# A change to a kernel

A Trainium2 kernel in raw Bass. Each change is traced through the code before it is run; then its result is given, and at the end why.

## The inputs

From the reference program:

~~~python
kernel_name = 'mk_seq_preln_d1_jaxref_r4_11a00e'
~~~

The reference program's inputs, by name, type and shape:

~~~text
L0_attn_x: float32 [2, 2048, 1024]
L0_attn_Wq_d: float32 [1024, 12]
L0_attn_bq_d: float32 [12]
L0_attn_W_qk: float32 [12, 128]
L0_attn_b_qk: float32 [128]
L0_attn_Wkv_d: float32 [1024, 4]
L0_attn_bkv_d: float32 [4]
L0_attn_Wv_u: float32 [4, 1024]
L0_attn_bv_u: float32 [1024]
L0_attn_Wo: float32 [1024, 1024]
L0_attn_bo: float32 [1024]
L0_ffn_lora_A: float32 [8, 16, 1024]
L0_ffn_lora_B: float32 [8, 1024, 16]
L0_ffn_W: float32 [1024, 1024]
L0_ffn_bias: float32 [1024]
L0_ffn_lora_weights: float32 [8]
~~~

## The kernel

This version passes the check below. Parts that the changes do not touch are left out, as marked.

~~~python
from contextlib import ExitStack
import concourse.bass as bass
from concourse import mybir
F32 = mybir.dt.float32
F32R = mybir.dt.float32r
BF16 = mybir.dt.bfloat16
I32 = mybir.dt.int32
ALU = mybir.AluOpType
ACT = mybir.ActivationFunctionType
AX = mybir.AxisListType
P = 128
N = 512
def build_block(nc, x, wq_d, bq_d, w_qk, b_qk, wkv_d, bkv_d, wv_u, bv_u, wo, bo,
                lora_a, lora_b, w_ffn, bias_ffn, lora_w, out):
    B, S, D = x.shape
    QL = wq_d.shape[1]
    L = wkv_d.shape[1]
    H = w_qk.shape[1] // L
    HD = wv_u.shape[1] // H
    NL, RANK = lora_a.shape[0], lora_a.shape[1]
    LORA_SCALE = 2.0
    EPS = 1e-5
    SCALE = L ** -0.5
    BOUND_LIMIT = 30.0
    T = B * S
    CHUNKS = T // N
    CB = S // N
    TT = N // P
    KT = S // P
    KB = D // P
    G4 = H // 4
    W5 = L + 1
    PROBS = 3
    PARTS = 3
    TILE = 32
    KEY_PART = (0, 0, 0, 1, 1, 2)
    QUERY_PART = (0, 1, 2, 0, 1, 0)
    BLOCKS = len(KEY_PART)
    KEYS = BLOCKS * W5
    QROW = 16
# ... lines 41 to 43 left out
    qd = nc.dram_tensor("q_parts", [H, KEYS, T], BF16, kind="Internal").ap()
    with ExitStack() as ctx:
        def sb(name, shape, dt):
            return ctx.enter_context(nc.sbuf_tensor(name, shape, dt))
        def sem(name):
            return ctx.enter_context(nc.semaphore(name))
        ps = ctx.enter_context(nc.psum_tensor("ps", [P, 8, N], F32))
# ... lines 51 to 59 left out
        bqk_sb = sb("bqk_sb", [P, 3], F32)
# ... lines 61 to 76 left out
        AREA = 2 * KB * D
# ... lines 78 to 80 left out
        q_f32 = area[:, 0:T]
# ... lines 82 to 85 left out
        CW = 3 * W5
# ... lines 87 to 93 left out
        q_parts = nc.alloc_sbuf_tensor_at("q_parts_sb", [P, 2, PARTS, N], BF16, offset=probs_at + 4 * 4 * N)
        part_f = sb("part_f", [P, 2, N], F32)
# ... lines 96 to 102 left out
        nw = sb("nw", [P, 2, 4, TT], F32)
# ... lines 104 to 111 left out
        x_tiles = [y, xt_b]
        xn_tiles = [xn, xn_b]
# ... lines 114 to 137 left out
        x_in = [[sem(f"x_in{half}_{t}") for t in range(TT)] for half in range(2)]
        norm_ready = sem("norm_ready")
        xn_ready = sem("xn_ready")
        t_ready = sem("t_ready")
        t_moved = sem("t_moved")
        down_done = sem("down_done")
        part_ready = sem("part_ready")
        spread_ps = sem("spread_ps")
        lat_ready = sem("lat_ready")
        q_ps = sem("q_ps")
        caug_ps = sem("caug_ps")
        caug_ready = sem("caug_ready")
        lat_split = sem("lat_split")
        q_read = sem("q_read")
        q_here = [sem("q_here0"), sem("q_here1")]
        q_split = sem("q_split")
        part_own = sem("part_own")
        q_stored = [sem("q_stored0"), sem("q_stored1")]
        abs_ready = sem("abs_ready")
        bound_w_ps = sem("bound_w_ps")
        bound_w_ready = sem("bound_w_ready")
        bound_ps = sem("bound_ps")
        shift_split = sem("shift_split")
        first_shift = sem("first_shift")
# ... lines 162 to 191 left out
        yb_ready = sem("yb_ready")
        out_done = [sem(f"out_done{t}") for t in range(TT)]
        block = ctx.enter_context(nc.Block())
        W_IN = 9 * 16
        LORA_IN = (6 + KB) * 16
        PAIRS = 2 * KT
        STEPS = G4 * KT
        BEHIND = 2
        UNITS = 2 * TT
        START = 2
        START_AT_2 = (t_moved, lat_ready, caug_ready, q_read, lat_split, caug_ps, q_ps, part_ready, spread_ps,
                      t_ready, ffn_moved, y_ready, proj_ready, o_back, ffn_ready)
        Q_STORES = 16 * BLOCKS
        Q_LOADS = 16 * 4
        SHIFTS = 16 * BLOCKS * (CHUNKS - 1)
        SHIFTS_0 = 16 * BLOCKS * (CB - 1)
        SCORE_SLOTS = 3
        SUMS, SHARED = 6, 7
        DENSE_AT = (4, 6, 8, 10, 12, 18, 20, 22, 24, 26)
        BURSTS = len(DENSE_AT) // 2
        BURST = -(-3 * KB // BURSTS)
        NEXT_AT = 14
        TILE_STEPS = DENSE_AT[-1] + 2
        TURN_BACK_AT = BEHIND + 3
        FIRST_AT = BEHIND + 5
        TILE_AT = [15, 15 + TILE_STEPS, 17 + 2 * TILE_STEPS, 17 + 3 * TILE_STEPS]
        TURN_AT = TILE_AT[2] - 2
        STORE_AT = [min(-(-(at + TILE_STEPS) // KT), G4 - 1) for at in TILE_AT]
        LOAD_AT = [min(g + 1, G4 - 1) for g in STORE_AT]
        PREP_LORA, PREP_VO, PREP_PART, PREP_BIAS, PREP_W = 2, 4, 6, 8, 10
        PREP_ALL = PREP_W + 4 * KB
        @block.sync
        def _(sp):
# ... lines 225 to 228 left out
            def first_tiles(half):
                for t in range(TT):
                    sp.dma_start(x_tiles[half][:, t, :], x_t[half * TT + t]).then_inc(x_in[half][t], 16)
            first_tiles(0)
            sp.dma_start(wkv_in, wkv_d.rearrange("(k p) n -> p k n", p=P)).then_inc(w_in, 16)
            sp.dma_start(wq_in, wq_d.rearrange("(k p) n -> p k n", p=P)).then_inc(w_in, 16)
            sp.wait_ge(wqk_zero, 2)
            for i in range(4):
                sp.dma_start(wqk_sb[32 * i + QROW:32 * i + QROW + QL, :], w_qk).then_inc(w_in, 16)
            sp.dma_start(bqk_sb[QROW:QROW + QL, 2:3], bq_d.rearrange("(p a) -> p a", a=1)).then_inc(w_in, 16)
            sp.dma_start(bkv_row, bkv_d.rearrange("(a n) -> a n", a=1)).then_inc(w_in, 16)
            sp.dma_start(bqk_sb[:, 0:1], b_qk.rearrange("(p a) -> p a", a=1)).then_inc(w_in, 16)
            first_tiles(1)
            sp.dma_start(bv_rows, bv_u.rearrange("(g p) -> g p", p=P)).then_inc(lora_in, 16)
            sp.dma_start(coef, lora_w.rearrange("(n a b) -> n a b", a=1, b=1).to_broadcast([NL, RANK, 1])
                         ).then_inc(lora_in, 16)
            sp.dma_start(attn_bias[:, :], bo.rearrange("(a n) -> a n", a=1).to_broadcast([P, D])).then_inc(lora_in, 16)
            sp.dma_start(ffn_bias[:, :], bias_ffn.rearrange("(a n) -> a n", a=1).to_broadcast([P, D])).then_inc(lora_in, 16)
            sp.dma_start(lora_a_sb[:, :], lora_a.rearrange("n r d -> (n r) d")).then_inc(lora_in, 16)
            def load_tiles(c, half):
                for t in range(TT):
                    sp.wait_ge(xn_ready, c * TT + t + 1)
                    sp.dma_start(x_tiles[half][:, t, :], x_t[(c + 2) * TT + t]).then_inc(x_in[half][t], 16)
            def store_q(c, slot):
                sp.wait_ge(q_split, c + 1)
                for i in range(BLOCKS):
                    sp.dma_start(qd[:, i * W5:i * W5 + L, bass.ds(c * N, N)], q_parts[:, slot, QUERY_PART[i], :]).then_inc(q_stored[slot], 16)
            for half in range(2):
                load_tiles(half, half)
            for i in range(1, CHUNKS // 2 - 1):
                for half in range(2):
                    load_tiles(i * 2 + half, half)
                    store_q(i * 2 + half - 2, half)
            def store_shifts(b):
                sp.wait_ge(shift_split, b + 1)
                for j in range(CB):
                    for i in range(BLOCKS):
                        sp.dma_start(qd[:, i * W5 + L, (b * CB + j) * N:(b * CB + j + 1) * N],
                                     shift_parts[32 * j:32 * j + H, QUERY_PART[i], :]
                                     ).then_inc(first_shift if b + j == 0 else shift_stored, 16)
            def load_q(c, g, slot, done):
                for h in range(4):
                    src = qd[bass.ds(g * 4 + h, 1), :, bass.ds(c * N, N)].rearrange("a r n -> (a r) n")
                    sp.dma_start(q_in[TILE * h:TILE * h + KEYS, slot, :], src).then_inc(done, 16)
            for c in (CHUNKS - 4, CHUNKS - 3):
                store_q(c, c % 2)
            store_shifts(0)
            sp.wait_ge(q_stored[0], Q_STORES * (CHUNKS // 2))
            sp.wait_ge(first_shift, BLOCKS * 16)
            load_q(0, 0, 0, q_loaded[0])
# ... lines 279 to 281 left out
            for slot in range(2):
                sp.wait_ge(q_stored[slot], Q_STORES * (1 + CHUNKS // 2))
            sp.wait_ge(shift_stored, SHIFTS)
            sp.wait_ge(tight_ok, 1)
            with sp.If(sp.value_load(tight[:, :], min_val=0, max_val=1) < 1):
                with sp.Fori(0, CHUNKS) as c:
# ... lines 288 to 292 left out
                    for i in range(BLOCKS):
                        sp.dma_start(qd[:, i * W5 + L, bass.ds(c * N, N)], shift_parts[0:H, QUERY_PART[i], :]).then_inc(m_stored, 16)
                    sp.wait_ge(m_stored, BLOCKS * 16)
                    sp.sem_inc(m_stored, -BLOCKS * 16)
                sp.wait_ge(q_loaded[0], Q_LOADS)
                load_q(0, 0, 0, m_reloaded)
            sp.wait_ge(t_ready, START + CHUNKS * KB)
            sp.dma_start(wv_in, wv_u).then_inc(lora_in, 16)
            for a in range(KB):
# ... lines 302 to 306 left out
            def load_w():
                for half in range(2):
                    sp.wait_ge(prep_ps, PREP_PART + half)
                    sp.dma_start(w_stage[half][:, :, :], w_ffn[half * 4 * P:(half + 1) * 4 * P, :]
                                 .rearrange("(a p) n -> p a n", p=P)).then_inc(stage_in[half], 16)
            def load_x(c, t, first):
                if first:
                    sp.wait_ge(prep_ps, PREP_W + 2 * KB - 1)
                else:
                    sp.wait_ge(out_done[t], c * 16)
                sp.dma_start(y[:, t, :], x_t[c * TT + t]).then_inc(x_back[t], 16)
            def store_out(p, t):
                sp.wait_ge(ffn_moved, START + (p * TT + t + 1) * 2)
                sp.dma_start(out_t[p * TT + t], y[:, t, :]).then_inc(out_done[t], 16)
# ... lines 321 to 346 left out
        def _(pool):
            pool.memset(wqk_sb[:, :], 0.0).then_inc(wqk_zero, 1)
            pool.memset(bqk_sb[:, 2:3], 0.0).then_inc(wqk_zero, 1)
            pool.memset(ident[:, :], 0.0).then_inc(pool_zero, 1)
            pool.wait_ge(pool_zero, 1)
            pool.affine_select(out=ident[:, :], in_=ident[:, :], compare_op=ALU.not_equal, fill=1.0, base=0,
                               pattern=[[-1, P]], channel_multiplier=1).then_inc(const_ok, 1)
            pool.memset(ones[:, :], 1.0).then_inc(const_ok, 1)
            pool.memset(w_down[:, :, :], 0.0).then_inc(const_ok, 1)
            pool.memset(spread[:, :], 0.0).then_inc(const_ok, 1)
            pool.memset(c_wide[:, :, :], 0.0).then_inc(zero_ok, 1)
            with pool.Fori(0, CHUNKS // 2) as i:
                for slot in range(2):
                    cols = bass.ds((i * 2 + slot) * N, N)
                    rest, parts = part_f[:, 1, :], q_parts[:, slot]
                    pool.wait_ge(q_here[slot], 2)
                    pool.sem_inc(q_here[slot], -2)
                    pool.tensor_tensor(rest, q_f32[:, cols], parts[:, 0, :], ALU.subtract).then_inc(part_own, 1)
                    pool.wait_ge(part_own, 1)
                    pool.tensor_copy(parts[:, 1, :], rest).then_inc(part_own, 1)
                    pool.wait_ge(part_own, 2)
                    pool.tensor_tensor(parts[:, 2, :], rest, parts[:, 1, :], ALU.subtract).then_inc(part_own, 1)
                    pool.wait_ge(part_own, 3)
                    pool.sem_inc(part_own, -3)
                    pool.sem_inc(q_split, 1)
            pool.wait_ge(prep_ok, PREP_W)
            with pool.Fori(0, CHUNKS) as c:
                for t in range(TT):
                    pool.wait_ge(x_back[t], (c + 1) * 16)
                    pool.tensor_tensor(y[:, t, :], y[:, t, :], attn_bias[:, :], ALU.add).then_inc(xb_ready, 1)
                for t in range(TT):
                    pool.wait_ge(xn_ready, (CHUNKS + c) * TT + t + 1)
                    pool.tensor_tensor(y[:, t, :], y[:, t, :], ffn_bias[:, :], ALU.add).then_inc(yb_ready, 1)
        @block.scalar
        def _(act):
            act.sem_inc(down_done, KB)
            def normalise(c, slot, t):
                if t == 0:
                    act.wait_ge(norm_ready, c + 1)
                nc.scalar.activation(xn_tiles[slot][:, t, :], x_tiles[slot][:, t, :], ACT.Identity,
                                     bias=nw[:, slot, 2, t:t + 1], scale=nw[:, slot, 3, t:t + 1]).then_inc(xn_ready, 1)
            def move_turned(c, kb):
                act.wait_ge(t_ready, START + c * KB + kb + 1)
                act.wait_ge(down_done, c * KB + kb + 1)
                nc.scalar.activation(x_turned[:, kb, :], ps[:, kb % 4, :], ACT.Copy).then_inc(t_moved, 1)
            def move_latents(c, slot):
                act.wait_ge(lat_split, START + c - 1)
                act.wait_ge(spread_ps, START + c + 1)
                nc.scalar.activation(lat[:, slot, :], ps[:, 5, :], ACT.Identity, bias=down_bias[:, 0:1]
                                     ).then_inc(lat_ready, 1)
            def move_products(c, slot, rounds):
                act.wait_ge(caug_ps, START + c + 1)
                nc.scalar.activation(c_wide[:, bass.ds(c * TT, TT), CW:CW + W5],
                                     ps[:, 6, :].rearrange("p (t m) -> p t m", t=TT)[:, :, 0:W5], ACT.Copy
                                     ).then_inc(caug_ready, 1)
                act.wait_ge(q_stored[slot], Q_STORES * (rounds + 1))
                act.wait_ge(q_ps, START + c + 1)
                nc.scalar.activation(q_parts[:, slot, 0, :], ps[:, 7, :], ACT.Identity, bias=bqk_sb[:, 1:2], scale=SCALE
                                     ).then_inc(q_here[slot], 1)
                nc.scalar.activation(q_f32[:, bass.ds(c * N, N)], ps[:, 7, :], ACT.Identity, bias=bqk_sb[:, 1:2], scale=SCALE
                                     ).then_inc(q_here[slot], 1)
                nc.scalar.activation(q_abs[:, bass.ds(c, 1), :].rearrange("p a n -> p (a n)"), ps[:, 7, :], ACT.Abs,
                                     bias=bqk_sb[:, 1:2], scale=SCALE).then_inc(q_read, 1)
            def move_parts(c):
                act.wait_ge(spread_ps, START + c)
                act.wait_ge(q_ps, START + c)
                act.wait_ge(down_done, (c + 2) * KB)
                nc.scalar.activation(down_part[:, :], ps[:, 4, :], ACT.Copy).then_inc(part_ready, 1)
            def move_chunk(c, slot, rounds, first=False, last=False):
                for kb in range(KB):
                    move_turned(c, kb)
                    if kb == 1 and not first:
                        move_parts(c - 1)
                    if kb in (0, 2, 4, 5) and not last:
                        if kb == 0 and not first:
                            act.wait_ge(t_ready, START + c * KB)
                        normalise(c + 1, 1 - slot, (0, 2, 4, 5).index(kb))
                    if kb == 4 and not first:
                        move_latents(c - 1, 1 - slot)
                    if kb == KB - 1 and not first:
                        move_products(c - 1, 1 - slot, rounds)
            for t in range(TT):
                normalise(0, 0, t)
            act.wait_ge(down_ok, 3)
            act.wait_ge(zero_ok, 1)
            move_chunk(0, 0, 0, first=True)
            for i in range(CHUNKS // 2 - 1):
                for half in range(2):
                    move_chunk(i * 2 + half + 1, 1 - half, i)
            move_chunk(CHUNKS - 1, 1, CHUNKS // 2 - 1, last=True)
            move_parts(CHUNKS - 1)
            move_latents(CHUNKS - 1, 1)
            move_products(CHUNKS - 1, 1, CHUNKS // 2 - 1)
            act.wait_ge(tight_ok, 1)
            with act.If(act.value_load(tight[:, :], min_val=0, max_val=1) < 1):
                with act.Fori(0, CHUNKS) as c:
                    nc.scalar.activation(lat[:, 0, :], q_f32[:, bass.ds(c * N, N)], ACT.Abs).then_inc(m_abs, 1)
                    act.wait_ge(m_used, 1)
                    act.sem_inc(m_used, -1)
            def exps(c, first):
                for step in range(STEPS):
                    for pair in range(2):
                        i = 2 * step + pair
                        act.wait_ge(s_ready, c * 2 * STEPS + i + 1)
                        if pair == 0 and first and step == 1:
                            for slot in range(2):
                                act.wait_ge(q_stored[slot], Q_STORES * (1 + CHUNKS // 2))
                        if pair == 0 and c * STEPS + step >= PROBS:
                            act.wait_ge(pv_done, c * STEPS + step - PROBS + 1)
                        nc.scalar.activation(probs[:, (c * STEPS + step) % PROBS, bass.ts(pair, 2 * N)],
                                             ps[:, 2 * (i % SCORE_SLOTS):2 * (i % SCORE_SLOTS) + 2, :]
# ... lines 458 to 462 left out
        @block.tensor
        def _(pe):
            pe.wait_ge(w_in, W_IN)
            pe.wait_ge(const_ok, 4)
            pe.wait_ge(down_ok, 1)
            nc.tensor.matmul(ps[:, 7, 0:1], bias_row, ones[0:1, 0:1], start=True, stop=True)
            nc.tensor.matmul(ps[:, 7, 1:2], wqk_sb[0:32, :], bqk_sb[0:32, 2:3], start=True, stop=True).then_inc(bias_ps, 1)
            pe.wait_ge(down_ok, 3)
            def turn_x(c, slot, kb):
                if kb >= 4:
                    pe.wait_ge(t_moved, START + c * KB + kb - 3)
                for t in range(TT):
                    last = nc.tensor.transpose(ps[:, kb % 4, bass.ts(t, P)], xn_tiles[slot][:, t, bass.ts(kb, P)], ident[:, :])
                last.then_inc(t_ready, 1)
            def down(c, four):
                pe.wait_ge(t_moved, START + c * KB + 4 * four + 4)
                if four == 0:
                    pe.wait_ge(part_ready, START + c)
                for i in range(4):
                    k = 4 * four + i
                    last = nc.tensor.matmul(ps[32 * i:32 * i + 32, 4, :], w_down[:, k, :], x_turned[:, k, :],
                                            start=(four == 0), stop=(four == 1))
                last.then_inc(down_done, 4)
            def sum_parts(c):
                pe.wait_ge(part_ready, START + c + 1)
                pe.wait_ge(lat_ready, START + c)
                nc.tensor.matmul(ps[:, 5, :], spread[:, :], down_part[:, :], start=True, stop=True).then_inc(spread_ps, 1)
            def use_latents(c, slot):
                pe.wait_ge(lat_ready, START + c + 1)
                pe.wait_ge(caug_ready, START + c)
                for t in range(TT):
                    last = nc.tensor.transpose(ps[:, 6, bass.ts(t, P)], lat[:, slot, bass.ts(t, P)], ident[:, :])
                last.then_inc(caug_ps, 1)
                pe.wait_ge(q_read, START + c)
                nc.tensor.matmul(ps[:, 7, :], wqk_sb[:, :], down_part[:, :], start=True, stop=True).then_inc(q_ps, 1)
            def largest(b):
                pe.wait_ge(c_max_ready, b + 1)
                nc.tensor.matmul(ps[:, 5, 0:1], sel_latent[:, :], c_maxb[:, b:b + 1], start=True, stop=True
                                 ).then_inc(bound_w_ps, 1)
            def bounds(b):
                pe.wait_ge(bound_w_ready, b + 1)
                for j in range(CB):
                    last = nc.tensor.matmul(ps[32 * j:32 * j + H, b, :], bound_w[:, b, :], q_abs[:, b * CB + j, :],
                                            start=True, stop=True)
                last.then_inc(bound_ps, 1)
            def stage1(c, slot, first=False, beside=None):
                pe.wait_ge(xn_ready, (c + 1) * TT)
                for kb in range(KB):
                    turn_x(c, slot, kb)
                    if kb == 1 and not first:
                        down(c - 1, 1)
                    if kb == 5:
                        down(c, 0)
                    if kb == 3 and not first:
                        if beside is bounds:
                            pe.wait_ge(bound_w_ready, 1)
                        sum_parts(c - 1)
                    if kb == 6 and not first:
                        use_latents(c - 1, 1 - slot)
                if beside:
                    beside(0)
# ... lines 524 to 565 left out
            def free_bank(m):
                pe.wait_ge(prep_ok, m)
            def turn_values():
                pe.wait_ge(lora_in, LORA_IN)
                for g in range(G4):
                    nc.tensor.transpose(ps[:, SHARED, bass.ts(g, L)], wv_in[:, bass.ts(g, P)], ident[0:L, 0:L])
                nc.tensor.transpose(ps[:, SHARED, G4 * L:G4 * L + G4], bv_rows, ident[0:G4, 0:G4]).then_inc(prep_ps, 1)
            def turn_lora(m):
                free_bank(m)
                for a in range(4):
                    last = nc.tensor.transpose(ps[:, SHARED, bass.ts(a, P)],
                                               lora_b_sb[:, (m - PREP_LORA) * 4 + a].rearrange("p n r -> p (n r)"), ident[:, :])
                last.then_inc(prep_ps, 1)
            def times_wo(m, weights, odd):
                half = m % 2
                if odd == 0:
                    free_bank(m)
                    pe.wait_ge(stage_in[half], 16)
                for g in range(odd, G4, 2):
                    i = g // 2
                    last = nc.tensor.matmul(ps[32 * i:32 * i + 32, SHARED, :], weights[:, g, :],
                                            w_stage[half][:, g // 2, bass.ts(g % 2, N)], start=(odd == 0), stop=(odd == 1))
                if odd == 1:
                    last.then_inc(prep_ps, 1)
            def sum_bias(m):
                free_bank(m)
                nc.tensor.matmul(ps[:, SHARED, :], ones[:, :], part_f[:, m % 2, :], start=True, stop=True
                                 ).then_inc(prep_ps, 1)
            def turn_w(k):
                kb, half = k % KB, k // KB
                free_bank(PREP_W + 2 * k)
                pe.wait_ge(stage_in[half], 32)
                if k == 4:
                    pe.wait_ge(o_normed, 1)
                for a in range(4):
                    last = nc.tensor.transpose(ps[:, SHARED, bass.ts(a, P)], w_stage[half][:, a, bass.ts(kb, P)], ident[:, :])
                last.then_inc(prep_ps, 1)
            def lora_update(k):
                free_bank(PREP_W + 2 * k + 1)
                nc.tensor.matmul(ps[:, SHARED, :], lora_a_sb[:, bass.ts(k % KB, P)],
                                 lora_bt[:, bass.ts(k // KB, N)], start=True, stop=True).then_inc(prep_ps, 1)
# ... lines 607 to 623 left out
            def scores(c, b, step, first):
                g, kt = divmod(step, KT)
                if step:
                    pe.wait_ge(exp_done, 2 * (c * STEPS + step) - 1)
                elif not first:
                    pe.wait_ge(exp_done, 2 * c * STEPS)
                for h in range(4):
                    at = 2 * ((2 * step + h // 2) % SCORE_SLOTS) + h % 2
                    last = nc.tensor.matmul(ps[:, at, :], key_t[TILE * h:TILE * h + KEYS, bass.ts(b * KT + kt, P)],
                                            q_in[TILE * h:TILE * h + KEYS, g % 2, :], start=True, stop=True)
                    if h % 2:
                        last.then_inc(s_ready, 1)
            def values(c, b, step):
                g, kt = divmod(step, KT)
                at = CW - W5 * (g % 4)
                pe.wait_ge(exp_done, 2 * (c * STEPS + step) + 2)
                for h in range(4):
                    last = nc.tensor.matmul(ps[32 * h:32 * h + 32, SUMS, :], c_wide[:, b * KT + kt, at:at + 32],
                                            probs[:, (c * STEPS + step) % PROBS, bass.ts(h, N)], start=(kt == 0 and g % 4 == 0),
                                            stop=(kt == KT - 1 and g % 4 == 3))
                last.then_inc(pv_done, 1)
            def turn_o(c, half):
                pe.wait_ge(o_moved, 2 * c + half + 1)
                for t in range(TT):
                    last = nc.tensor.transpose(ps[:, SHARED, bass.ts(t, P)], o_sb[:, bass.ts(t, P)], ident[:, :])
                last.then_inc(o_turned, 1)
            THREE = ((0, 0), (0, 1), (1, 0))
            def turn_back(p):
                pe.wait_ge(o_normed, (p + 1) * 2)
                for t in range(TT):
                    last = nc.tensor.transpose(ps[:, SHARED, bass.ts(t, P)], o_q[:, t, :], ident[:, :])
                last.then_inc(o_back, 1)
            def project(p, t, n, bank):
                for i, (a, b) in enumerate(THREE):
                    last = nc.tensor.matmul(ps[:, bank, :], o_t[:, a, bass.ts(t, P)], w_vo[:, b, bass.ts(n, N)],
                                            start=(i == 0), stop=(i == 2))
                last.then_inc(proj_ready, 1)
            def turn_xn(p, t, u, bank):
                pe.wait_ge(xn_ready, (CHUNKS + p) * TT + t + 1)
                for a in range(4):
                    last = nc.tensor.transpose(ps[:, bank, bass.ts(a, P)], xn[:, t, bass.ts(4 * u + a, P)], ident[:, :])
                last.then_inc(t_ready, 1)
            def dense(p, t, half, kb, bank):
                for i, (a, b) in enumerate(THREE):
                    last = nc.tensor.matmul(ps[:, bank, :], xn_t[:, t % 2, a, kb, :], w_eff[:, b, kb, bass.ts(half, N)],
                                            start=(kb + i == 0), stop=(kb == KB - 1 and i == 2))
                if kb == KB - 1:
                    last.then_inc(ffn_ready, 1)
            PRODUCTS = [(kb, i) for kb in range(KB) for i in range(3)]
            def dense_burst(p, t, half, j):
                for kb, i in PRODUCTS[BURST * j:BURST * (j + 1)]:
                    a, b = THREE[i]
                    last = nc.tensor.matmul(ps[:, SHARED, :], xn_t[:, t % 2, a, kb, :], w_eff[:, b, kb, bass.ts(half, N)],
                                            start=(kb + i == 0), stop=(kb == KB - 1 and i == 2))
                if j == BURSTS - 1:
                    last.then_inc(ffn_ready, 1)
# ... lines 680 to 755 left out
            def project_last(t):
                if t >= 2:
                    pe.wait_ge(y_ready, START + (p * TT + t - 1) * 2)
                for n in range(2):
                    project(p, t, n, 2 * (t % 2) + n)
            def turn_last(t):
                for u in range(2):
                    if t:
                        pe.wait_ge(t_moved, START + CHUNKS * KB + (p * TT + t - 1) * 2 + u + 1)
                    turn_xn(p, t, u, 4 + u)
# ... lines 766 to 781 left out
        def _(dve):
            class Chain:
                def __init__(self, s):
                    self.sem, self.n = s, 0
                def put(self, ins):
                    self.n += 1
                    ins.then_inc(self.sem, 1)
                def wait(self):
                    dve.wait_ge(self.sem, self.n)
                def then(self, ins):
                    self.put(ins)
                    self.wait()
                def end(self):
                    self.wait()
                    dve.sem_inc(self.sem, -self.n)
            def measure(ch, tile, t):
                for n in range(2):
                    ch.put(nc.vector.bn_stats(stats[:, t, n, :], tile[:, t, bass.ts(n, N)]))
            def deviations(ch, slot=0, tiles=range(TT)):
# ... lines 801 to 813 left out
                ch.end()
            def normalise(tiles=range(TT)):
                for t in tiles:
                    nc.vector.tensor_scalar(xn[:, t, :], y[:, t, :], mv[:, t, 0:1], nw[:, 0, 3, t:t + 1],
                                            ALU.subtract, ALU.mult).then_inc(xn_ready, 1)
            def split_shift(rows, bank, done, smallest=None, then=None):
                ch = Chain(v_shift)
# ... lines 821 to 830 left out
                ch.end()
                nc.vector.tensor_tensor(parts[:, 2, :], rest, parts[:, 1, :], ALU.subtract).then_inc(done, 1)
            def split_three_pass(high, low, bank_part, moved):
                ch = Chain(v_hi)
                ch.then(nc.vector.tensor_copy(high, bank_part))
                ch.end()
                nc.vector.tensor_tensor(low, bank_part, high.bitcast(F32), ALU.subtract).then_inc(moved, 1)
            def statistics(rounds, half):
                ch = Chain(v_ln)
                for t in range(TT):
                    dve.wait_ge(x_in[half][t], rounds * 16)
                    measure(ch, x_tiles[half], t)
                deviations(ch, half)
                nc.vector.scalar_tensor_tensor(out=nw[:, half, 2, :], in0=mv[:, :, 0], scalar=-1.0, in1=nw[:, half, 3, :],
                                               op0=ALU.mult, op1=ALU.mult).then_inc(norm_ready, 1)
            def split_latents(c, slot, meanwhile=None):
                ch = Chain(v_lat)
                cols = bass.ds(c * N, N)
                src = lat[:, slot, :]
                dve.wait_ge(lat_split, START + c)
                dve.wait_ge(lat_ready, START + c + 1)
                rest = part_f[:, 0, :]
                ch.put(nc.vector.tensor_copy(part_b[:, 0, :], src))
                ch.put(nc.vector.tensor_reduce(c_max[:, bass.ds(c, 1)], src, AX.X, ALU.max, apply_absolute_value=True))
                ch.wait()
                if meanwhile:
                    meanwhile()
                ch.then(nc.vector.scalar_tensor_tensor(out=rest, in0=part_b[:, 0, :], scalar=less_high[:, 0:1], in1=src,
                                                       op0=ALU.mult, op1=ALU.add))
                ch.then(nc.vector.tensor_copy(part_b[:, 1, :], rest))
                ch.end()
                nc.vector.scalar_tensor_tensor(out=key_t[:, cols], in0=part_b[:, 1, :], scalar=less_high[:, 1:2], in1=rest,
                                               op0=ALU.mult, op1=ALU.add).then_inc(lat_split, 1)
            def largest(b):
                nc.vector.tensor_reduce(c_maxb[:, b:b + 1], c_max[:, bass.ts(b, CB)], AX.X, ALU.max).then_inc(c_max_ready, 1)
            def weigh(b):
                dve.wait_ge(bound_w_ps, b + 1)
                nc.vector.tensor_scalar(bound_w[:, b, :], head_of_row[:, :], ps[:, 5, 0:1], None, ALU.mult
                                        ).then_inc(bound_w_ready, 1)
            def judge():
                nc.vector.tensor_reduce(shift_min[:, B:B + 1], shift_min[:, 0:B], AX.X, ALU.min).then_inc(min_ready, 1)
                dve.wait_ge(tight_ps, 1)
                ch = Chain(v_set)
                ch.then(nc.vector.tensor_reduce(tight_f[:, :], ps[0:1, 7, 0:P], AX.X, ALU.min))
                ch.end()
                nc.vector.tensor_scalar(tight[:, :], tight_f[:, :], -BOUND_LIMIT, None, ALU.is_ge).then_inc(tight_ok, 1)
                dve.wait_ge(first_shift, BLOCKS * 16)
                dve.wait_ge(shift_stored, SHIFTS_0)
# ... lines 879 to 893 left out
            dve.wait_ge(w_in, W_IN)
            ch.put(nc.vector.tensor_scalar(less_high[:, :], less_high[:, :], -1.0, None, ALU.mult))
            ch.put(nc.vector.tensor_copy(w_down[:, :, 0:L], wkv_in))
            for h in range(4):
                for i in range(KEYS // W5):
                    ch.put(nc.vector.tensor_copy(bias_row[:, TILE * h + W5 * i:TILE * h + W5 * i + L], bkv_row))
                ch.put(nc.vector.memset(bias_row[:, TILE * h:TILE * h + W5 * KEY_PART.index(1)]
                                        .rearrange("p (i d) -> p i d", d=W5)[:, :, L:W5], 1.0))
            ch.put(nc.vector.tensor_copy(w_down[:, :, QROW:QROW + QL], wq_in))
            ch.wait()
            ch.end()
            dve.sem_inc(down_ok, 1)
            dve.wait_ge(bias_ps, 1)
            nc.vector.tensor_copy(down_bias[:, :], ps[:, 7, 0:1]).then_inc(down_ok, 1)
            nc.vector.tensor_scalar(bqk_sb[:, 1:2], ps[:, 7, 1:2], bqk_sb[:, 0:1], SCALE, ALU.add, ALU.mult).then_inc(down_ok, 1)
            statistics(1, 1)
            dve.wait_ge(xn_ready, TT)
            statistics(2, 0)
            for i in range(CHUNKS // 2 - 2):
                for half in range(2):
                    dve.wait_ge(xn_ready, (i * 2 + half + 2) * TT)
                    statistics(i + 2 + half, 1 - half)
                    split_latents(i * 2 + half, half)
            dve.wait_ge(lat_split, START + CB)
            largest(0)
            dve.wait_ge(xn_ready, (CHUNKS - 2) * TT)
            statistics(CHUNKS // 2, 1)
            split_latents(CB, 0)
            weigh(0)
            split_latents(CB + 1, 1)
            split_latents(CB + 2, 0)
            dve.wait_ge(bound_ps, 1)
            split_shift(P, 0, shift_split, shift_min[:, 0:1])
            split_latents(CB + 3, 1, lambda: largest(1))
            weigh(1)
# ... lines 929 to 931 left out
            dve.wait_ge(tight_ok, 1)
            with dve.If(dve.value_load(tight[:, :], min_val=0, max_val=1) < 1):
                dve.wait_ge(shift_stored, SHIFTS)
                with dve.Fori(0, CHUNKS) as c:
                    with dve.Fori(0, G4) as g:
                        for u in range(4 * TT):
                            dve.wait_ge(m_scores, u + 1)
                            nc.vector.tensor_reduce(row_max[:, u % TT, bass.ds(g * 4 + u // TT, 1)],
                                                    ps[:, 4 * (u % 2):4 * (u % 2) + KT // 4, :], AX.XY, ALU.max
                                                    ).then_inc(m_max, 1)
# ... lines 942 to 959 left out
            for half in range(2):
                m = PREP_LORA + half
                dve.wait_ge(prep_ps, m)
                nc.vector.tensor_scalar(lora_bt[:, bass.ts(half, N)], ps[:, SHARED, :], coef, LORA_SCALE,
                                        ALU.mult, ALU.mult).then_inc(prep_ok, 1)
            for half in range(2):
                m = PREP_VO + half
                dve.wait_ge(prep_ps, m)
                split_three_pass(w_vo[:, 0, bass.ts(half, N)], w_vo[:, 1, bass.ts(half, N)], ps[:, SHARED, :], prep_ok)
            for half in range(2):
                m = PREP_PART + half
                dve.wait_ge(prep_ps, m)
                nc.vector.tensor_copy(part_f[:, m % 2, :], ps[:, SHARED, :]).then_inc(prep_ok, 1)
            for half in range(2):
                m = PREP_BIAS + half
                dve.wait_ge(prep_ps, m)
                nc.vector.tensor_tensor(attn_bias[:, bass.ts(half, N)], ps[:, SHARED, :], attn_bias[:, bass.ts(half, N)],
                                        ALU.add).then_inc(prep_ok, 1)
            def move_w(k):
                m, kb, cols = PREP_W + 2 * k, k % KB, bass.ts(k // KB, N)
                base = part_f[:, k % 2, :]
                dve.wait_ge(prep_ps, m)
                nc.vector.tensor_copy(base, ps[:, SHARED, :]).then_inc(prep_ok, 1)
                dve.wait_ge(prep_ok, m + 1)
                dve.wait_ge(prep_ps, m + 1)
                ch = Chain(v_set)
                ch.then(nc.vector.tensor_tensor(base, ps[:, SHARED, :], base, ALU.add))
                ch.end()
                split_three_pass(w_eff[:, 0, kb, cols], w_eff[:, 1, kb, cols], base, prep_ok)
            def move_o(c, half, first=False):
                dve.wait_ge(pv_done, (c * 2 + half + 1) * 4 * KT)
                if not first:
                    dve.wait_ge(o_turned, c * 2 + half)
                nc.vector.tensor_copy(o_sb[:, :], ps[:, SUMS, :]).then_inc(o_moved, 1)
            def norm_o(c, half):
                dve.wait_ge(o_turned, c * 2 + half + 1)
                dve.wait_ge(o_back, START + c)
                turned = ps[:, SHARED, :].rearrange("p (t h m) -> p t h m", t=TT, h=4)[:, :, :, 0:4 * W5]
                turned = turned.rearrange("p t h (g d) -> p t h g d", d=W5)
                nc.vector.reciprocal(recip[:, :, :, :], turned[:, :, :, :, L]).then_inc(v_rec, 1)
                dve.wait_ge(v_rec, c * 2 + half + 1)
                for t in range(TT):
                    last = nc.vector.tensor_tensor(
                        o_q[:, t, 64 * half:64 * half + 64].rearrange("p (g h d) -> p h g d", h=4, d=L),
                        turned[:, t, :, :, 0:L], recip[:, t, :, :].unsqueeze(3).to_broadcast([P, 4, 4, L]), ALU.mult)
                last.then_inc(o_normed, 1)
            def split_o(p):
                dve.wait_ge(proj_ready, START + p * 2 * TT)
                dve.wait_ge(o_back, START + p + 1)
                split_three_pass(o_t[:, 0, :], o_t[:, 1, :], ps[:, SHARED, :], o_t_ready)
            def residual(p, t, banks, ch):
                dve.wait_ge(xb_ready, p * TT + t + 1)
                for n in range(2):
                    dve.wait_ge(proj_ready, START + (p * TT + t) * 2 + n + 1)
                    nc.vector.tensor_tensor(y[:, t, bass.ts(n, N)], ps[:, banks[n], :], y[:, t, bass.ts(n, N)], ALU.add
                                            ).then_inc(y_ready, 1)
                    dve.wait_ge(y_ready, START + (p * TT + t) * 2 + n + 1)
                    ch.put(nc.vector.bn_stats(stats[:, t, n, :], y[:, t, bass.ts(n, N)]))
            def move_xn(p, t, banks):
                dve.wait_ge(ffn_ready, START + (p * TT + max(t - 1, 0)) * 2)
                for u in range(2):
                    dve.wait_ge(t_ready, START + CHUNKS * KB + (p * TT + t) * 2 + u + 1)
                    split_three_pass(xn_t[:, t % 2, 0, 4 * u:4 * u + 4, :].rearrange("p a n -> p (a n)"),
                                     xn_t[:, t % 2, 1, 4 * u:4 * u + 4, :].rearrange("p a n -> p (a n)"),
                                     ps[:, banks[u], :], t_moved)
            def add_dense(p, t, half, bank=SHARED):
                dve.wait_ge(yb_ready, p * TT + t + 1)
                dve.wait_ge(ffn_ready, START + (p * TT + t) * 2 + half + 1)
                nc.vector.tensor_tensor(y[:, t, bass.ts(half, N)], ps[:, bank, :], y[:, t, bass.ts(half, N)], ALU.add
                                        ).then_inc(ffn_moved, 1)
# ... lines 1030 to 1035 left out
            def tile_in(p, t):
                ch = Chain(v_ln)
                residual(p, t, (SHARED, SHARED), ch)
                deviations(ch, tiles=range(t, t + 1))
                normalise(range(t, t + 1))
            for c in range(1, CHUNKS):
# ... lines 1042 to 1044 left out
                split_o(p)
                dve.wait_ge(t_ready, START + CHUNKS * KB + p * UNITS)
                tile_in(p, 0)
                for t in range(TT):
# ... lines 1049 to 1060 left out
            split_o(p)
            dve.wait_ge(t_ready, START + CHUNKS * KB + p * UNITS)
            for t in range(TT):
                ch = Chain(v_ln)
# ... lines 1065 to 1074 left out
_INS = ["L0_attn_x", "L0_attn_Wq_d", "L0_attn_bq_d", "L0_attn_W_qk", "L0_attn_b_qk", "L0_attn_Wkv_d", "L0_attn_bkv_d",
        "L0_attn_Wv_u", "L0_attn_bv_u", "L0_attn_Wo", "L0_attn_bo", "L0_ffn_lora_A", "L0_ffn_lora_B", "L0_ffn_W",
        "L0_ffn_bias", "L0_ffn_lora_weights"]
def kernel(**inputs):
# ... lines 1079 to 1084 left out
    for name in _INS:
        a = _np.ascontiguousarray(inputs[name])
        arrays[f"in_{name}_dram"] = a
        args.append(nc.dram_tensor(f"in_{name}_dram", a.shape, _mybir.dt.from_np(a.dtype), kind="ExternalInput").ap())
    shape = inputs["L0_attn_x"].shape
    args.append(nc.dram_tensor("out_0_dram", shape, F32, kind="ExternalOutput").ap())
# ... lines 1091 to 1094 left out
~~~

## The check

Each version is built for the chip and then run in the instruction-level simulator with its race detector on. The run must end, and the outputs must be finite and agree with the reference within bounds. A version can fail by a data race, a semaphore race, a deadlock, NaN or inf, wrong values, a read of memory that it has not written, or a refusal by the build. The simulator fills memory that was never written with NaN and refuses most reads of bytes that still belong to an earlier tile.

## Change 1, to the kernel above

~~~diff
--- before.py
+++ after.py
@@ -149,7 +149,8 @@
         caug_ready = sem("caug_ready")
         lat_split = sem("lat_split")
         q_read = sem("q_read")
-        q_here = [sem("q_here0"), sem("q_here1")]
+        q_here = sem("q_here")
+        xn_pool = sem("xn_pool")
         q_split = sem("q_split")
         part_own = sem("part_own")
         q_stored = [sem("q_stored0"), sem("q_stored1")]
@@ -198,6 +199,8 @@
         STEPS = G4 * KT
         BEHIND = 2
         UNITS = 2 * TT
+        XN_ACT = TT - 1
+        XN_START = CHUNKS * XN_ACT
         START = 2
         START_AT_2 = (t_moved, lat_ready, caug_ready, q_read, lat_split, caug_ps, q_ps, part_ready, spread_ps,
                       t_ready, ffn_moved, y_ready, proj_ready, o_back, ffn_ready)
@@ -247,7 +250,10 @@
             sp.dma_start(lora_a_sb[:, :], lora_a.rearrange("n r d -> (n r) d")).then_inc(lora_in, 16)
             def load_tiles(c, half):
                 for t in range(TT):
-                    sp.wait_ge(xn_ready, c * TT + t + 1)
+                    if t < XN_ACT:
+                        sp.wait_ge(xn_ready, c * XN_ACT + t + 1)
+                    else:
+                        sp.wait_ge(xn_pool, c + 1)
                     sp.dma_start(x_tiles[half][:, t, :], x_t[(c + 2) * TT + t]).then_inc(x_in[half][t], 16)
             def store_q(c, slot):
                 sp.wait_ge(q_split, c + 1)
@@ -355,27 +361,41 @@
             pool.memset(w_down[:, :, :], 0.0).then_inc(const_ok, 1)
             pool.memset(spread[:, :], 0.0).then_inc(const_ok, 1)
             pool.memset(c_wide[:, :, :], 0.0).then_inc(zero_ok, 1)
-            with pool.Fori(0, CHUNKS // 2) as i:
-                for slot in range(2):
-                    cols = bass.ds((i * 2 + slot) * N, N)
-                    rest, parts = part_f[:, 1, :], q_parts[:, slot]
-                    pool.wait_ge(q_here[slot], 2)
-                    pool.sem_inc(q_here[slot], -2)
-                    pool.tensor_tensor(rest, q_f32[:, cols], parts[:, 0, :], ALU.subtract).then_inc(part_own, 1)
-                    pool.wait_ge(part_own, 1)
-                    pool.tensor_copy(parts[:, 1, :], rest).then_inc(part_own, 1)
-                    pool.wait_ge(part_own, 2)
-                    pool.tensor_tensor(parts[:, 2, :], rest, parts[:, 1, :], ALU.subtract).then_inc(part_own, 1)
-                    pool.wait_ge(part_own, 3)
-                    pool.sem_inc(part_own, -3)
-                    pool.sem_inc(q_split, 1)
+            def normalise_last(c):
+                slot, t = c % 2, TT - 1
+                pool.wait_ge(norm_ready, c + 1)
+                if c >= 2:
+                    pool.wait_ge(t_ready, START + (c - 1) * KB)
+                pool.tensor_scalar(xn_tiles[slot][:, t, :], x_tiles[slot][:, t, :], nw[:, slot, 3, t:t + 1],
+                                   nw[:, slot, 2, t:t + 1], ALU.mult, ALU.add).then_inc(xn_pool, 1)
+            def split_q(c):
+                slot, q = c % 2, q_f32[:, c * N:(c + 1) * N]
+                rest, parts = part_f[:, 1, :], q_parts[:, slot]
+                pool.wait_ge(q_here, c + 1)
+                pool.wait_ge(q_stored[slot], Q_STORES * (c // 2 + 1))
+                pool.tensor_copy(parts[:, 0, :], q).then_inc(part_own, 1)
+                pool.wait_ge(part_own, 1)
+                pool.tensor_tensor(rest, q, parts[:, 0, :], ALU.subtract).then_inc(part_own, 1)
+                pool.wait_ge(part_own, 2)
+                pool.tensor_copy(parts[:, 1, :], rest).then_inc(part_own, 1)
+                pool.wait_ge(part_own, 3)
+                pool.tensor_tensor(parts[:, 2, :], rest, parts[:, 1, :], ALU.subtract).then_inc(part_own, 1)
+                pool.wait_ge(part_own, 4)
+                pool.sem_inc(part_own, -4)
+                pool.sem_inc(q_split, 1)
+            normalise_last(0)
+            normalise_last(1)
+            for c in range(CHUNKS):
+                if c + 2 < CHUNKS:
+                    normalise_last(c + 2)
+                split_q(c)
             pool.wait_ge(prep_ok, PREP_W)
             with pool.Fori(0, CHUNKS) as c:
                 for t in range(TT):
                     pool.wait_ge(x_back[t], (c + 1) * 16)
                     pool.tensor_tensor(y[:, t, :], y[:, t, :], attn_bias[:, :], ALU.add).then_inc(xb_ready, 1)
                 for t in range(TT):
-                    pool.wait_ge(xn_ready, (CHUNKS + c) * TT + t + 1)
+                    pool.wait_ge(xn_ready, XN_START + c * TT + t + 1)
                     pool.tensor_tensor(y[:, t, :], y[:, t, :], ffn_bias[:, :], ALU.add).then_inc(yb_ready, 1)
         @block.scalar
         def _(act):
@@ -399,12 +419,9 @@
                 nc.scalar.activation(c_wide[:, bass.ds(c * TT, TT), CW:CW + W5],
                                      ps[:, 6, :].rearrange("p (t m) -> p t m", t=TT)[:, :, 0:W5], ACT.Copy
                                      ).then_inc(caug_ready, 1)
-                act.wait_ge(q_stored[slot], Q_STORES * (rounds + 1))
                 act.wait_ge(q_ps, START + c + 1)
-                nc.scalar.activation(q_parts[:, slot, 0, :], ps[:, 7, :], ACT.Identity, bias=bqk_sb[:, 1:2], scale=SCALE
-                                     ).then_inc(q_here[slot], 1)
                 nc.scalar.activation(q_f32[:, bass.ds(c * N, N)], ps[:, 7, :], ACT.Identity, bias=bqk_sb[:, 1:2], scale=SCALE
-                                     ).then_inc(q_here[slot], 1)
+                                     ).then_inc(q_here, 1)
                 nc.scalar.activation(q_abs[:, bass.ds(c, 1), :].rearrange("p a n -> p (a n)"), ps[:, 7, :], ACT.Abs,
                                      bias=bqk_sb[:, 1:2], scale=SCALE).then_inc(q_read, 1)
             def move_parts(c):
@@ -417,15 +434,15 @@
                     move_turned(c, kb)
                     if kb == 1 and not first:
                         move_parts(c - 1)
-                    if kb in (0, 2, 4, 5) and not last:
+                    if kb in (0, 2, 4) and not last:
                         if kb == 0 and not first:
                             act.wait_ge(t_ready, START + c * KB)
-                        normalise(c + 1, 1 - slot, (0, 2, 4, 5).index(kb))
+                        normalise(c + 1, 1 - slot, kb // 2)
                     if kb == 4 and not first:
                         move_latents(c - 1, 1 - slot)
                     if kb == KB - 1 and not first:
                         move_products(c - 1, 1 - slot, rounds)
-            for t in range(TT):
+            for t in range(XN_ACT):
                 normalise(0, 0, t)
             act.wait_ge(down_ok, 3)
             act.wait_ge(zero_ok, 1)
@@ -506,7 +523,8 @@
                                             start=True, stop=True)
                 last.then_inc(bound_ps, 1)
             def stage1(c, slot, first=False, beside=None):
-                pe.wait_ge(xn_ready, (c + 1) * TT)
+                pe.wait_ge(xn_ready, (c + 1) * XN_ACT)
+                pe.wait_ge(xn_pool, c + 1)
                 for kb in range(KB):
                     turn_x(c, slot, kb)
                     if kb == 1 and not first:
@@ -659,7 +677,7 @@
                                             start=(i == 0), stop=(i == 2))
                 last.then_inc(proj_ready, 1)
             def turn_xn(p, t, u, bank):
-                pe.wait_ge(xn_ready, (CHUNKS + p) * TT + t + 1)
+                pe.wait_ge(xn_ready, XN_START + p * TT + t + 1)
                 for a in range(4):
                     last = nc.tensor.transpose(ps[:, bank, bass.ts(a, P)], xn[:, t, bass.ts(4 * u + a, P)], ident[:, :])
                 last.then_inc(t_ready, 1)
@@ -907,16 +925,19 @@
             nc.vector.tensor_copy(down_bias[:, :], ps[:, 7, 0:1]).then_inc(down_ok, 1)
             nc.vector.tensor_scalar(bqk_sb[:, 1:2], ps[:, 7, 1:2], bqk_sb[:, 0:1], SCALE, ALU.add, ALU.mult).then_inc(down_ok, 1)
             statistics(1, 1)
-            dve.wait_ge(xn_ready, TT)
+            def normalised(chunks):
+                dve.wait_ge(xn_ready, chunks * XN_ACT)
+                dve.wait_ge(xn_pool, chunks)
+            normalised(1)
             statistics(2, 0)
             for i in range(CHUNKS // 2 - 2):
                 for half in range(2):
-                    dve.wait_ge(xn_ready, (i * 2 + half + 2) * TT)
+                    normalised(i * 2 + half + 2)
                     statistics(i + 2 + half, 1 - half)
                     split_latents(i * 2 + half, half)
             dve.wait_ge(lat_split, START + CB)
             largest(0)
-            dve.wait_ge(xn_ready, (CHUNKS - 2) * TT)
+            normalised(CHUNKS - 2)
             statistics(CHUNKS // 2, 1)
             split_latents(CB, 0)
             weigh(0)
~~~

### Trace

1. Inventory of the diff.
 - Semaphores: `q_here[2]` becomes one `q_here`; `xn_pool` is new.
 - Constants `XN_ACT = TT - 1 = 3` and `XN_START = CHUNKS * 3` (TT = 512/128 = 4).
 - SP `load_tiles`: tiles 0 to 2 wait on `xn_ready`, tile 3 on `xn_pool`.
 - Pool: `normalise_last(c)` (x_tiles, xn_tiles, nw) and an unrolled `split_q(c)` (q_f32, q_parts, part_f[:, 1]); the phase-2 wait uses `XN_START`.
 - ACT: the `q_parts` part-0 write and its `q_stored` wait go; tiles 0, 1, 2 are normalised at kb 0, 2, 4.
 - PE: `stage1` waits on both semaphores; `turn_xn` uses `XN_START`.
 - DVE: `normalised(chunks)` waits on both.

2. Semaphore count. Two `q_here` semaphores become one and `xn_pool` is added, so the total is unchanged. No buffer is added.

3. Do the ACT counts match? Before the loop ACT normalises t = 0..2 of chunk 0, bringing `xn_ready` to 3. `move_chunk(c)` does `kb // 2` = 0, 1, 2 for chunk c+1, and the last chunk does none. The phase-1 total is 3*CHUNKS = `XN_START`. SP's `c * XN_ACT + t + 1` gives 1, 2, 3 for chunk 0 and 7, 8, 9 for chunk 2, in ACT's order. DVE adds later; its first phase-2 increment gives `XN_START + 1`, which `turn_xn(0, 0)` and the pool's first `yb` wait expect. Any `xn_ready` wait in left-out lines cannot be checked. The printed counts agree.

4. Is the pool's read of x ordered? `norm_ready >= c+1` is raised by the last DVE instruction of `statistics`, after `x_in[half][t]` was waited on for every tile. The nw row 3 it reads was produced before `ch.end()` in `deviations` (partly left out; the visible end is there), and row 2 is the instruction carrying the increment. So x and nw are complete when the pool starts. The reload of tile 3 waits `xn_pool >= c+1`, raised on completion of the read. This closes for chunk 0 (value 1) and every later one.

5. Can DVE overwrite nw too early? `statistics(2, 0)`, chunk 2, follows `normalised(1)`: `xn_ready >= 3`, `xn_pool >= 1`. In the loop, i = 1, half = 0 has `normalised(4)` and then chunk 5's statistics on slot 1, whose last user was chunk 3; four chunks done covers it. The last, `normalised(CHUNKS - 2)`, covers chunk CHUNKS-3 before chunk CHUNKS-1. Each closes.

6. Can the pool overwrite xn before PE has read it? Chunk c shares a slot with c-2. The pool waits `t_ready >= START + (c-1)*KB`, meaning all turns of chunks 0..c-2. For c = 2 that is 2 + 8 = 10, the end of chunk 0. Chunks 0 and 1 are first uses. Could chunk 1's tile be written earlier than before, over weight staging? ACT previously passed `down_ok >= 3` first; the pool only has `norm_ready >= 2`. That increment comes from `statistics(1, 1)`, printed after `ch.wait()` on the weight copies and `wait_ge(bias_ps, 1)`, so PE's bias matmuls and the DVE weight copies are past. The closing line is `statistics(1, 1)` itself.

7. PE reads tile 3 in `turn_x`. `stage1` waits `xn_ready >= 3(c+1)` and `xn_pool >= c+1`, so all four tiles are written.

8. Operands. `pool.tensor_scalar` reads x in SBUF with two `[P, 1]` scalars from nw, both F32, satisfying the same-dtype rule for scalar pairs, and writes xn in SBUF. No PSUM is touched; per the Trainium skill's PSUM page, GpSimd could not reach it. Arithmetic: x*nw3 + nw2 with nw2 = -mean*nw3, the formula ACT applied through scale and bias. Correct.

9. `split_q`. ACT raises `q_here` once per chunk on the `q_f32` write; the pool waits c+1. There is one producer in chunk order and no clear, so the wait has one meaning. Part 0 is now a cast of q_f32 rather than a write by ACT; the remainder is formed from that same part, so the three parts still sum to q. Pool chain: the copy raises `part_own` to 1, then 2, 3, 4, each waited on before the next dependent instruction. This meets the GPSIMD page's warning about consecutive pool instructions. Then -4 follows the wait for 4, and `q_split` follows that, so SP's store sees finished bytes.

10. Does the removed ACT wait leave q_parts exposed? ACT's `rounds + 1` for chunk c was c//2 + 1. The pool now waits `q_stored[slot] >= Q_STORES * (c // 2 + 1)` before its first write. Chunk 2 waits 192, covering the initial credit (its line is left out, implied by the final value 1 + CHUNKS//2) plus chunk 0's six stores. ACT's other outputs there, q_f32 columns and q_abs rows, are distinct per chunk. ACT's later write over q_parts through probs keeps its wait at step 1 in `exps`. Bank 7 is still released by `q_read`, on ACT's last read. Closed.

11. Can the in-order pool deadlock? Its order is norm 0, 1, 2, split 0, norm 3, split 1, and so on. Norm c+2 needs x of chunk c+2, loaded by `load_tiles(c)`, which on SP follows `store_q(c-3)`, needing split c-3; the pool has already done split c-1. It also needs PE's `stage1(c)`, whose pool input is norm c, already done. Inside `stage1(c)`, `use_latents(c-1)` needs `lat_ready`, and ACT's `move_latents(c-1)` needs `split_latents` only through c-3. DVE reaches that after statistics of chunk c, whose load follows `store_q(c-5)`. No link returns to split c.

12. Split c needs `store_q(c-2)`, which follows `load_tiles(c)` on SP; that load needs norm c, earlier on the pool. Split c also needs `q_here` from ACT's `move_chunk(c+1)`, requiring norm c+1, also earlier. Last trips: `store_q(CHUNKS-3)` precedes `store_shifts(0)`, so split CHUNKS-1 is not held behind the shifts. DVE's `statistics` of the last chunk needs `normalised(CHUNKS-2)`, supplied by norm CHUNKS-3 before split CHUNKS-5. No cycle appears.

13. Phase change. part_f[:, 1] and q_f32 are reused after the final `q_stored` waits, which depend on the last `q_split`. The pool's last x and xn accesses precede `xn_pool = CHUNKS`, waited on by PE's final `stage1`; printed later users such as `load_x` follow PE through `prep_ps`. Aliases in left-out lines cannot be checked.

14. Weighing. No printed line yields a fault. The riskiest new access is the pool's write of xn tile 3 running ahead of ACT; it is closed by `pool.wait_ge(t_ready, START + (c - 1) * KB)` and, for chunk 1, by `norm_ready >= 2`. Remaining doubt lies in left-out waits and aliases. The forecast is a pass.

Verdict before the run: it passes the check (chance of passing: 86 in 100).

### Result

The version failed with a data race.

~~~text
PsumBankConflict: PSUM bank conflict (core 0): PE WRITE(ps) and the earlier Activation READ(ps) both use PSUM bank 1, partitions 0-31, and nothing orders them: the earlier instruction is Activation instruction #12 and engine PE is only synchronized with Activation instructions through #11.
Prior Instruction I-1035 : ACT Activation wait:S[down_done]>=6 out=[dt.float32@area_set+14848:[[16384, 128], [1, 512]]] in=[dt.float32@ps_set+512:[[4096, 128], [1, 512]], 0, 1, 0] func=ActivationFunctionType.Copy  update:S[t_moved]++1
Current Instruction I-6543 :  PE Matmult out=[dt.float32@ps_set+512:[[4096, 128], [1, 128]]] in=[dt.float32@ident_set:[[128, 128], [1, 128]], dt.float32@area_set+4224:[[16384, 128], [1, 128]]] start_tensor_calc=True stop_tensor_calc=True is_transpose=True tile_size=(128, 128) tile_position=(0, 0) 
~~~

## Trying a fix

PE writes bank 1 over an unordered Activation read. Activation #12 waits for `down_done` 6, so it is `move_turned(0, 5)`: three early normalises, then moves and normalises interleaved, reach `kb == 5` twelfth. PE's write is `turn_x(1, 1, 1)`. `turn_x` has no `t_moved` wait below `kb` 4; the bank's release was implied by `xn_ready >= (c + 1) * TT`, whose fourth normalise followed `move_turned(c, 5)`. With `if kb in (0, 2, 4) and not last:` the last increment is #11, after `move_turned(0, 4)`. `xn_pool` implies nothing about that read. A repair must make PE wait for the previous chunk's sixth move before `kb` 1. Bank 0 keeps its cover through #11, and banks 2 and 3 through the `t_moved` wait of `down(c - 1, 1)`; only bank 1 needs one.

~~~diff
--- before.py
+++ after.py
@@ -527,4 +527,6 @@
                 pe.wait_ge(xn_pool, c + 1)
                 for kb in range(KB):
+                    if kb == 1 and not first:
+                        pe.wait_ge(t_moved, START + c * KB - 2)
                     turn_x(c, slot, kb)
                     if kb == 1 and not first:
~~~

The new count is `START + (c - 1) * KB + 6`, exactly the move of `kb` 5 in the previous chunk, so bank 1 is read before PE writes it. Chunk 0 is skipped by `first`. That move needs nothing that PE does for chunk c, and PE waited behind it before the change, so no cycle arises. No semaphore or space is added. The remaining risk is another order once carried by the fourth normalise, in left-out lines; a pass is likely. Chance of passing: 86 in 100.

The patched version passed the check.

The run confirms that the added wait closes the race and that no further fault shows; the patched version was not run on a chip. The patch cures the fault and adds no order beyond the missing edge: the bank 0 turn may still precede `move_turned(c - 1, 5)`, which the original order forbade. All of change 1 stays. One index in the text before the patch is off: the fourth normalise counted by `xn_ready >= (c + 1) * TT` is chunk c's, and it followed `move_turned(c - 1, 5)`, not `move_turned(c, 5)`. That `first` marks just chunk 0 rests on `stage1` calls in left-out lines. No other printed place needs mending.

## Why change 1 failed

Where one engine rewrites partitions of a PSUM bank that another engine reads, the write must be ordered after the read, and a wait carries that order only if an increment it counts is ordered after the read. Before the change, ACT's program order put `move_turned(c - 1, 5)` ahead of the fourth normalisation of chunk c, so the `xn_ready` wait of `stage1(c)` carried this order with no wait of its own for the bank. The Trainium skill's PSUM page says that the hardware neither arbitrates nor stalls: a collision raises an error and corrupts reads. A chip could therefore end the run with that error and wrong data in `x_turned`; no chip run shows it.

The trace in hindsight. Step 7 is true in what it states, but it stopped short. It took `xn_ready >= 3(c+1)` and `xn_pool >= c+1` as proof that the four xn tiles were written, and never asked what else the old wait had ordered. The PSUM output of `turn_x` was not visited. Step 3 listed the normalisations at kb 0, 2, 4 but did not place them against `move_turned`. Listing ACT's order around kb 4 and 5, beside `if kb >= 4` and the place of `down(c - 1, 1)` after `turn_x` at kb 1, would have shown bank 1 unguarded at every chunk boundary.

Step 14's "No printed line yields a fault" is therefore false, and it named xn tile 3 as the riskiest access instead of the PSUM banks. The deciding counts in steps 3 and 7 hold, and the patched version keeps them unchanged.

To carry over. When part of an engine's work moves elsewhere and a semaphore's last increment lands earlier in that engine's stream, list the instructions that the old last increment stood behind, and find the order that remains for each SBUF buffer or PSUM bank that they use and another engine uses next.
